# A change to a kernel

A Trainium2 kernel in raw Bass. Each change is traced through the code before it is run; then its result is given, and at the end why.

## The inputs

From the reference program:

~~~python
kernel_name = 'mk_macaron_d1_jaxref_r8_10ed35'
~~~

The reference program's inputs, by name, type and shape:

~~~text
L0_attn_x: float32 [8, 512, 128]
L0_attn_ln_w: float32 [128]
L0_attn_ln_b: float32 [128]
L0_attn_tmk: float32 [128]
L0_attn_tmv: float32 [128]
L0_attn_tmr: float32 [128]
L0_attn_decay_w: float32 [128]
L0_attn_Wk: float32 [128, 128]
L0_attn_Wv: float32 [128, 128]
L0_attn_Wr: float32 [128, 128]
L0_attn_Wo: float32 [128, 128]
L0_ffn_wf: float32 [128, 128]
L0_ffn_uf: float32 [128, 128]
L0_ffn_bf: float32 [128]
L0_ffn_wi: float32 [128, 128]
L0_ffn_ui: float32 [128, 128]
L0_ffn_bi: float32 [128]
L0_ffn_wc: float32 [128, 128]
L0_ffn_uc: float32 [128, 128]
L0_ffn_bc: float32 [128]
L0_ffn_wo: float32 [128, 128]
L0_ffn_uo: float32 [128, 128]
L0_ffn_bo: float32 [128]
L0_ffn_in_c: float32 [128]
~~~

## The kernel

This version passes the check below.

~~~python
from contextlib import ExitStack
import concourse.bass as bass
from concourse import mybir
F32 = mybir.dt.float32
F32R = mybir.dt.float32r
ALU = mybir.AluOpType
ACT = mybir.ActivationFunctionType
P = 128
T = 8
N = 512
NT = N // P
HALF = N // 2
EPS = 1e-5
WEIGHTS = ["wi", "wc", "wf", "wo", "ui", "uc", "uf", "uo", "Wk", "Wv", "Wr", "Wo"]
VECTORS = ["bi", "bc", "bf", "bo", "in_c", "decay_w", "ln_w", "ln_b", "tmk", "tmv", "tmr"]
GATES = 3
def macaron_kernel(nc, x, out, weights, vectors):
    ctx = ExitStack()
    with ctx:
        def sb(name, shape, dt=F32):
            return ctx.enter_context(nc.sbuf_tensor(name, shape, dt))
        def sem(name):
            return ctx.enter_context(nc.semaphore(name))
        X = sb("X", [P, T, NT, P])
        H = sb("H", [P, T, N])
        w_t = sb("w_t", [P, len(WEIGHTS), P])
        wx_hi, wx_lo = sb("wx_hi", [P, 4, P], F32R), sb("wx_lo", [P, 4, P], F32R)
        wc_hi, wc_lo = sb("wc_hi", [P, 4, P], F32R), sb("wc_lo", [P, 4, P], F32R)
        mix = sb("mix", [P, 6, P])
        mix_hi, mix_lo = sb("mix_hi", [P, 6, P], F32R), sb("mix_lo", [P, 6, P], F32R)
        v_cols = sb("v_cols", [P, len(VECTORS)])
        tm_cols = sb("tm_cols", [P, 6])
        decay = sb("decay", [P, 1])
        start_bias = sb("start_bias", [P, GATES])
        ident = sb("ident", [P, P])
        minus_half = sb("minus_half", [P, NT])
        bn = sb("bn", [P, 3, 2, NT, 6])
        mv = sb("mv", [P, 3, 2, NT, 2])
        sc = sb("sc", [P, 3, 2, 8, NT])
        y_rows = sb("y_rows", [P, 2, NT, P])
        x_hi, x_lo = sb("x_hi", [P, T, N], F32R), sb("x_lo", [P, T, N], F32R)
        gate = sb("gate", [P, GATES, N])
        ig, fc, c = sb("ig", [P, N]), sb("fc", [P, N]), sb("c", [P, N])
        c_hi, c_lo = sb("c_hi", [P, N], F32R), sb("c_lo", [P, N], F32R)
        x1 = sb("x1", [P, 2, NT, P])
        z_rows = sb("z_rows", [P, 2, NT, P])
        res = sb("res", [P, 2, NT, P])
        a = sb("a", [P, N])
        a_hi, a_lo = sb("a_hi", [P, 2, N + 2], F32R), sb("a_lo", [P, 2, N + 2], F32R)
        k_sb, kv, s_sb = sb("k_sb", [P, N]), sb("kv", [P, N]), sb("s_sb", [P, N])
        r_sb, ro = sb("r_sb", [P, N]), sb("ro", [P, N])
        bank = [ctx.enter_context(nc.psum_tensor(f"bank{i}", [P, N], F32)) for i in range(8)]
        ps_t0 = bank[0:2]
        ps_t = bank[0]
        ps_h = bank[1:8] + bank[5:6]
        ps_half = [bank[2:5], bank[5:8]]
        ps_k, ps_v, ps_r, ps_o = bank[1], bank[2], bank[3], bank[4]
        ps_gate = bank[5:8]
        ps_last = bank[1:5] + bank[0:1] + bank[5:8]
        S = {}
        def s(name):
            if name not in S:
                S[name] = sem(name)
            return S[name]
        V = {n: v_cols[:, i:i + 1] for i, n in enumerate(VECTORS)}
        gate_bias = [V["bi"], V["bc"], V["bf"]]
        def bias(t, g):
            return start_bias[:, g:g + 1] if isinstance(t, int) and t == 0 else gate_bias[g]
        gate_fn = [ACT.Sigmoid, ACT.Tanh, ACT.Sigmoid]
        def wait(eng, name, value):
            if isinstance(value, int) and value <= 0:
                return
            eng.wait_ge(s(name), value)
        def run_slots(eng, slot, first, loop_from, loop_to, last):
            for i in range(first, loop_from):
                slot(i, i % 2)
            if loop_to > loop_from:
                assert (loop_to - loop_from) % 2 == 0 and loop_from % 2 == 0
                if LOOPS:
                    with eng.Fori(loop_from, loop_to - 1, 2) as i:
                        slot(i, 0)
                        slot(i + 1, 1)
                else:
                    for i in range(loop_from, loop_to):
                        slot(i, i % 2)
            for i in range(loop_to, last):
                slot(i, i % 2)
        def flat(tile):
            return tile.rearrange("p n d -> p (n d)")
        block = ctx.enter_context(nc.Block())
        def load_weights(eng, group):
            eng.dma_start(w_t[:, 4 * group:4 * group + 4], weights[:, 4 * group:4 * group + 4]).then_inc(s(f"w{group}_loaded"), 16)
        @block.sync
        def _(sp):
            sp.dma_start(X[:, 0], x[0]).then_inc(s("x0_loaded"), 16)
            load_weights(sp, 0)
            sp.dma_start(X[:, 1], x[1]).then_inc(s("x1_loaded"), 16)
            for t in range(2, T):
                sp.dma_start(X[:, t], x[t]).then_inc(s(f"x{t}_loaded"), 16)
            load_weights(sp, 2)
            for t in range(T):
                sp.wait_ge(s("out_ready"), t + 1)
                sp.dma_start(out[t], X[:, t]).then_inc(s("stored"), 16)
            sp.wait_ge(s("stored"), 16 * T)
        @block.scalar
        def _(act):
            sc_e = nc.scalar
            act.dma_start(v_cols[:], vectors).then_inc(s("v_loaded"), 16)
            load_weights(act, 1)
            def normalise(dst, src, ln, par, scale_at, bias_at, done, tiles=range(NT)):
                for n in tiles:
                    i = sc_e.activation(dst[:, n], src[:, n], ACT.Identity,
                                        scale=sc[:, ln, par, scale_at, n:n + 1], bias=sc[:, ln, par, bias_at, n:n + 1])
                if n == NT - 1 or done == "y2":
                    i.then_inc(s(done), 1)
            act.wait_ge(s("v_loaded"), 16)
            sc_e.activation(decay[:], V["decay_w"], ACT.Sigmoid).then_inc(s("decay_ready"), 1)
            act.wait_ge(s("w1_loaded"), 16)
            sc_e.activation(flat(wc_hi[:]), flat(w_t[:, 4:8]), ACT.Copy).then_inc(s("wc_hi"), 1)
            def y0(t, par, tiles=range(NT)):
                if isinstance(t, int) and t >= T:
                    return
                wait(act, "sc0", t + 1)
                wait(act, "t0", t - 1)
                normalise(y_rows[:, par], X[:, t], 0, par, 1, 3, "y0", tiles)
            def hi0(t, par):
                if isinstance(t, int) and t >= T:
                    return
                wait(act, "t0", t + 1)
                sc_e.activation(x_hi[:, t], ps_t0[par][:], ACT.Copy).then_inc(s("x0_hi"), 1)
            y0(0, 0)
            hi0(0, 0)
            y0(1, 1)
            hi0(1, 1)
            act.wait_ge(s("start_bias"), 1)
            def slot0(t, par):
                for hf in range(2):
                    cols = slice(hf * HALF, (hf + 1) * HALF)
                    for g in range(GATES):
                        wait(act, f"gate1_mm{hf}", GATES * t + g + 1)
                        wait(act, f"ig1_{hf}" if g < 2 else f"fc1_{hf}", t)
                        sc_e.activation(gate[:, g, cols], ps_half[hf][g][:, :HALF], gate_fn[g],
                                        bias=bias(t, g)).then_inc(s(f"gate1_{hf}"), 1)
                    if isinstance(t, int) and t == 0:
                        if hf == 1:
                            y0(2, 0)
                            y0(3, 1)
                            hi0(2, 0)
                    else:
                        if hf == 0:
                            hi0(t + 2, par)
                        y0(t + 3, 1 - par, range(2 * hf, 2 * hf + 2))
            run_slots(act, slot0, 0, 2, T - 4, T)
            def tanh1(t):
                wait(act, "h1_mm", t + 1)
                sc_e.activation(H[:, t], ps_h[t][:], ACT.Tanh, bias=V["bo"]).then_inc(s("h1"), 1)
            def z1(t, par, tiles=range(NT)):
                wait(act, "sc1", t + 1)
                wait(act, "t1", t - 1)
                normalise(z_rows[:, par], x1[:, par], 1, par, 1, 3, "z1", tiles)
            def a1(t, par):
                wait(act, "t1", t + 1)
                wait(act, "a_lo", t)
                wait(act, "r_mm", t - 1)
                ps = ps_t if isinstance(t, int) and t == 0 else ps_r
                sc_e.activation(a[:], ps[:], ACT.Identity, scale=V["ln_w"], bias=V["ln_b"]).then_inc(s("a"), 1)
                sc_e.activation(a_hi[:, par, 2:], ps[:], ACT.Identity, scale=V["ln_w"], bias=V["ln_b"]).then_inc(s("a_hi"), 1)
            for t in range(4):
                tanh1(t)
            z1(0, 0)
            tanh1(4)
            a1(0, 0)
            tanh1(5)
            def slot1(t, par):
                tp, qpar = t - 1, 1 - par
                now = not (isinstance(t, int) and t >= T)
                nxt = not (isinstance(t, int) and t + 1 >= T)
                before = not (isinstance(t, int) and t < 1)
                if nxt and before:
                    z1(t + 1, qpar, range(NT // 2))
                if now:
                    wait(act, "k_mm", t + 1)
                    wait(act, "kv", t)
                    sc_e.activation(k_sb[:], ps_k[:], ACT.Copy).then_inc(s("k"), 1)
                if nxt:
                    z1(t + 1, qpar, range(NT // 2, NT) if before else range(NT))
                if before:
                    wait(act, "sc2", tp + 1)
                    wait(act, "t2", tp - 1)
                    normalise(y_rows[:, qpar], X[:, tp], 2, qpar, 1, 3, "y2", range(NT) if now else range(NT // 2))
                if now:
                    wait(act, "r_mm", t + 1)
                    wait(act, "ro", t)
                    sc_e.activation(r_sb[:], ps_r[:], ACT.Sigmoid).then_inc(s("r"), 1)
                if not before:
                    tanh1(6)
                if before:
                    wait(act, "t2", tp + 1)
                    sc_e.activation(x_hi[:, tp], ps_t[:], ACT.Copy).then_inc(s("x2_hi"), 1)
                if nxt:
                    a1(t + 1, qpar)
                if before:
                    for g in range(GATES):
                        wait(act, "gate2_mm", GATES * tp + g + 1)
                        wait(act, "ig2" if g < 2 else "fc2", tp)
                        sc_e.activation(gate[:, g], ps_gate[g][:], gate_fn[g],
                                        bias=bias(tp, g)).then_inc(s("gate2"), 1)
                if not before:
                    tanh1(7)
            run_slots(act, slot1, 0, 2, 6, T + 1)
            for t in range(T):
                wait(act, "h2_mm", t + 1)
                sc_e.activation(H[:, t], ps_last[t][:], ACT.Tanh, bias=V["bo"]).then_inc(s("h2"), 1)
        @block.gpsimd
        def _(pool):
            g_e = nc.gpsimd
            g_e.memset(ident[:], 0.0).then_inc(s("pool_init"), 1)
            g_e.memset(minus_half[:], -0.5).then_inc(s("pool_init"), 1)
            pool.wait_ge(s("pool_init"), 2)
            g_e.affine_select(out=ident[:], in_=ident[:], compare_op=ALU.not_equal, fill=1.0,
                              base=0, pattern=[[-1, P]], channel_multiplier=1).then_inc(s("ident_ready"), 1)
            def chain(ops, own, t, done_at):
                for n, op in enumerate(ops):
                    i = op()
                    if n + 1 in done_at:
                        i.then_inc(s(done_at[n + 1]), 1)
                        if n + 1 < len(ops):
                            wait(pool, done_at[n + 1], t + 1)
                    else:
                        i.then_inc(s(own), 1)
                        wait(pool, own, (len(ops) - len(done_at)) * t + n + 1 - sum(d <= n for d in done_at))
            def scalars(ln, t, par, own, done, used):
                mean, var = mv[:, ln, par, :, 0], mv[:, ln, par, :, 1]
                q = [sc[:, ln, par, i] for i in range(8)]
                wait(pool, used, t - 1)
                by, plus = (1.0 + EPS, EPS * EPS) if ln == 1 else (1.0, EPS)
                ops = [
                    lambda: g_e.tensor_scalar(q[0], var, by, plus, ALU.mult, ALU.add),
                    lambda: g_e.tensor_tensor(q[1], q[0], minus_half[:], ALU.pow),
                    lambda: g_e.tensor_scalar(q[2], mean, -1.0, 0.0, ALU.mult, ALU.add),
                    lambda: g_e.tensor_tensor(q[3], q[2], q[1], ALU.mult),
                ]
                if ln == 1:
                    ops += [
                        lambda: g_e.tensor_scalar(q[4], var, 1.0, EPS, ALU.mult, ALU.add),
                        lambda: g_e.tensor_tensor(q[7], q[4], minus_half[:], ALU.pow),
                        lambda: g_e.tensor_tensor(q[6], q[2], q[7], ALU.mult),
                        lambda: g_e.tensor_scalar(q[5], q[7], 1.0, 1.0, ALU.mult, ALU.add),
                    ]
                chain(ops, own, t, {4: done, 8: "sc1b"} if ln == 1 else {4: done})
            def sc0(t, par):
                if isinstance(t, int) and t >= T:
                    return
                wait(pool, "mv0", t + 1)
                scalars(0, t, par, "own0", "sc0", "y0")
            for t in range(3):
                sc0(t, t % 2)
            def mix_part(t):
                if t in (1, 2, 3):
                    j = t - 1
                    for prev in range(2):
                        i = g_e.tensor_scalar(mix[:, 2 * j + prev], w_t[:, 8 + j], tm_cols[:, 2 * j + prev:2 * j + prev + 1],
                                              0.0, ALU.mult, ALU.add)
                    if j == 2:
                        i.then_inc(s("mix_ready"), 1)
                if t == 5:
                    g_e.tensor_scalar(flat(mix_hi[:]), flat(mix[:]), 1.0, 0.0, ALU.mult, ALU.add).then_inc(s("mix_hi"), 1)
                if t == 6:
                    pool.wait_ge(s("mix_hi"), 1)
                    g_e.tensor_tensor(flat(mix_lo[:]), flat(mix[:]), flat(mix_hi[:]).bitcast(F32), ALU.subtract).then_inc(s("mix_lo"), 1)
            pool.wait_ge(s("w2_loaded"), 16)
            pool.wait_ge(s("tm_ready"), 1)
            def slot0(t, par):
                if t == 5:
                    pool.wait_ge(s("mix_ready"), 1)
                for hf in range(2):
                    cols = slice(hf * HALF, (hf + 1) * HALF)
                    wait(pool, f"gate1_{hf}", GATES * t + 2)
                    wait(pool, f"c1_{hf}", t)
                    g_e.tensor_tensor(ig[:, cols], gate[:, 0, cols], gate[:, 1, cols],
                                      ALU.mult).then_inc(s(f"ig1_{hf}"), 1)
                    if hf == 0 and t == 0:
                        sc0(3, 1)
                    if hf == (1 if t == 0 else 0):
                        sc0(t + 4, par)
                mix_part(t)
            run_slots(pool, slot0, 0, 2, 2, T)
            def res1(t, par):
                wait(pool, "sc1b", t + 1)
                wait(pool, "x2", t - 1)
                for n in range(NT):
                    i = g_e.tensor_scalar(res[:, par, n], x1[:, par, n], sc[:, 1, par, 5, n:n + 1],
                                          sc[:, 1, par, 6, n:n + 1], ALU.mult, ALU.add)
                i.then_inc(s("res1"), 1)
            def sc1(t, par):
                wait(pool, "mv1", t + 1)
                scalars(1, t, par, "own1", "sc1", "z1")
            sc1(0, 0)
            res1(0, 0)
            sc1(1, 1)
            def slot1(t, par):
                tp, qpar = t - 1, 1 - par
                nxt = not (isinstance(t, int) and t + 1 >= T)
                nxt2 = not (isinstance(t, int) and t + 2 >= T)
                before = not (isinstance(t, int) and t < 1)
                if before:
                    wait(pool, "mv2", tp + 1)
                    scalars(2, tp, qpar, "own2", "sc2", "y2")
                if isinstance(t, int) and t == T:
                    wait(pool, "sc2", T)
                    wait(pool, "t2", tp - 1)
                    for n in range(NT // 2, NT):
                        i = g_e.tensor_scalar(y_rows[:, qpar, n], X[:, tp, n], sc[:, 2, qpar, 1, n:n + 1],
                                              sc[:, 2, qpar, 3, n:n + 1], ALU.mult, ALU.add)
                    i.then_inc(s("y2_rest"), 1)
                if nxt:
                    res1(t + 1, qpar)
                if nxt2:
                    sc1(t + 2, par)
                if before and not (isinstance(t, int) and tp >= T - 2):
                    wait(pool, "gate2", GATES * tp + 2)
                    wait(pool, "c2", tp)
                    g_e.tensor_tensor(ig[:], gate[:, 0], gate[:, 1], ALU.mult).then_inc(s("ig2"), 1)
            run_slots(pool, slot1, 0, 2, 6, T + 1)
        @block.vector
        def _(dve):
            v_e = nc.vector
            def stats(src, ln, t, par, own, done, used):
                wait(dve, used, t - 1)
                for n in range(NT):
                    i = v_e.bn_stats(bn[:, ln, par, n], src[:, n])
                i.then_inc(s(own), 1)
                wait(dve, own, t + 1)
                for n in range(NT):
                    i = v_e.bn_aggr(mv[:, ln, par, n], bn[:, ln, par, n])
                i.then_inc(s(done), 1)
            def bn_part(src, ln, par, n, own):
                i = v_e.bn_stats(bn[:, ln, par, n], src[:, n])
                if n == NT - 1:
                    i.then_inc(s(own), 1)
            def aggregate_part(ln, par, n, done):
                i = v_e.bn_aggr(mv[:, ln, par, n], bn[:, ln, par, n])
                if n == NT - 1:
                    i.then_inc(s(done), 1)
            def stats0(t, par):
                if isinstance(t, int) and t >= T:
                    return
                wait(dve, f"x{t}_loaded", 16)
                stats(X[:, t], 0, t, par, "bn0", "mv0", "sc0")
            def lo0(t, par):
                if isinstance(t, int) and t >= T:
                    return
                wait(dve, "x0_hi", t + 1)
                v_e.tensor_tensor(x_lo[:, t], ps_t0[par][:], x_hi[:, t].bitcast(F32),
                                  ALU.subtract).then_inc(s("x0_lo"), 1)
            v_e.memset(ig[:], 0.0)
            v_e.memset(a_hi[:, :, 0:2].bitcast(F32), 0.0)
            v_e.memset(a_lo[:, :, 0:2].bitcast(F32), 0.0).then_inc(s("pad_ready"), 1)
            stats0(0, 0)
            stats0(1, 1)
            dve.wait_ge(s("v_loaded"), 16)
            dve.wait_ge(s("w0_loaded"), 16)
            v_e.tensor_copy(flat(wx_hi[:]), flat(w_t[:, 0:4])).then_inc(s("wx_hi"), 1)
            dve.wait_ge(s("wx_hi"), 1)
            v_e.tensor_tensor(flat(wx_lo[:]), flat(w_t[:, 0:4]), flat(wx_hi[:]).bitcast(F32), ALU.subtract).then_inc(s("wx_ready"), 1)
            dve.wait_ge(s("wc_hi"), 1)
            v_e.tensor_tensor(flat(wc_lo[:]), flat(w_t[:, 4:8]), flat(wc_hi[:]).bitcast(F32), ALU.subtract).then_inc(s("wc_ready"), 1)
            for j, name in enumerate(("tmk", "tmv", "tmr")):
                v_e.tensor_copy(tm_cols[:, 2 * j:2 * j + 1], V[name])
                i = v_e.tensor_scalar(tm_cols[:, 2 * j + 1:2 * j + 2], V[name], -1.0, 1.0, ALU.mult, ALU.add)
            i.then_inc(s("tm_ready"), 1)
            stats0(2, 0)
            dve.wait_ge(s("start_mm"), 1)
            v_e.tensor_tensor(start_bias[:], ps_t0[1][:, 0:GATES], v_cols[:, 0:GATES], ALU.add).then_inc(s("start_bias"), 1)
            lo0(0, 0)
            stats0(3, 1)
            lo0(1, 1)
            stats0(4, 0)
            def forget(t, cols):
                if isinstance(t, int) and t == 0:
                    return v_e.tensor_scalar(fc[:, cols], gate[:, 2, cols], V["in_c"], 0.0, ALU.mult, ALU.add)
                return v_e.tensor_tensor(fc[:, cols], gate[:, 2, cols], c[:, cols], ALU.mult)
            def slot0(t, par):
                ahead = not (isinstance(t, int) and t + 5 >= T)
                for hf in range(2):
                    cols = slice(hf * HALF, (hf + 1) * HALF)
                    def between(n):
                        if ahead and hf == 0:
                            bn_part(X[:, t + 5], 0, 1 - par, n, "bn0")
                        elif ahead and n < 2:
                            wait(dve, "sc0", t + 4)
                            aggregate_part(0, 1 - par, 2 * n, "mv0")
                            aggregate_part(0, 1 - par, 2 * n + 1, "mv0")
                    if ahead:
                        if hf == 0:
                            wait(dve, f"x{t + 5}_loaded", 16)
                        else:
                            wait(dve, "bn0", t + 6)
                    wait(dve, f"gate1_{hf}", GATES * (t + 1))
                    forget(t, cols).then_inc(s(f"fc1_{hf}"), 1)
                    between(0)
                    wait(dve, f"fc1_{hf}", t + 1)
                    wait(dve, f"ig1_{hf}", t + 1)
                    v_e.tensor_tensor(c[:, cols], fc[:, cols], ig[:, cols], ALU.add).then_inc(s(f"c1_{hf}"), 1)
                    between(1)
                    wait(dve, f"c1_{hf}", t + 1)
                    v_e.tensor_copy(c_hi[:, cols], c[:, cols]).then_inc(s(f"c1_hi{hf}"), 1)
                    between(2)
                    wait(dve, f"c1_hi{hf}", t + 1)
                    v_e.tensor_tensor(c_lo[:, cols], c[:, cols], c_hi[:, cols].bitcast(F32),
                                      ALU.subtract).then_inc(s(f"c1_lo{hf}"), 1)
                    between(3)
                    if hf == 0 and not (isinstance(t, int) and t == 0):
                        lo0(t + 2, par)
                if isinstance(t, int) and t == 0:
                    lo0(2, 0)
            run_slots(dve, slot0, 0, 2, 2, T)
            def front1(t, par):
                wait(dve, "th", t + 1)
                wait(dve, "res1", t - 1)
                wait(dve, "z1", t - 1)
                v_e.scalar_tensor_tensor(out=flat(x1[:, par]), in0=ps_t[:], scalar=0.5, in1=flat(X[:, t]),
                                         op0=ALU.mult, op1=ALU.add).then_inc(s("x1"), 1)
            def stats1(t, par):
                wait(dve, "x1", t + 1)
                stats(x1[:, par], 1, t, par, "bn1", "mv1", "sc1b")
            def low_a(t, par):
                wait(dve, "a_hi", t + 1)
                wait(dve, "r_mm", t - 1)
                v_e.tensor_tensor(a_lo[:, par, 2:], a[:], a_hi[:, par, 2:].bitcast(F32), ALU.subtract).then_inc(s("a_lo"), 1)
            front1(0, 0)
            stats1(0, 0)
            front1(1, 1)
            stats1(1, 1)
            low_a(0, 0)
            def c_new(t):
                wait(dve, "fc2", t + 1)
                wait(dve, "ig2", t + 1)
                v_e.tensor_tensor(c[:], fc[:], ig[:], ALU.add).then_inc(s("c2"), 1)
            def c_high(t):
                wait(dve, "c2", t + 1)
                if isinstance(t, int) and t == 0:
                    wait(dve, "h1_mm", T)
                v_e.tensor_copy(c_hi[:], c[:]).then_inc(s("c2_hi"), 1)
            def c_rest(t):
                wait(dve, "c2_hi", t + 1)
                v_e.tensor_tensor(c_lo[:], c[:], c_hi[:].bitcast(F32), ALU.subtract).then_inc(s("c2_lo"), 1)
            def slot1(t, par):
                tp, qpar = t - 1, 1 - par
                now = not (isinstance(t, int) and t >= T)
                nxt = not (isinstance(t, int) and t + 1 >= T)
                nxt2 = not (isinstance(t, int) and t + 2 >= T)
                before = not (isinstance(t, int) and t < 1)
                before2 = not (isinstance(t, int) and t < 2)
                if before2:
                    c_new(t - 2)
                    c_high(t - 2)
                    if not now:
                        c_rest(t - 2)
                if now:
                    wait(dve, "k", t + 1)
                    wait(dve, "v_mm", t + 1)
                    v_e.tensor_tensor(kv[:], ps_v[:], k_sb[:], ALU.mult).then_inc(s("kv"), 1)
                    wait(dve, "kv", t + 1)
                    wait(dve, "o_mm", t)
                    v_e.tensor_tensor_scan(s_sb[:], decay[:, 0:1].to_broadcast([P, N]), kv[:], 0.0,
                                           ALU.mult, ALU.add).then_inc(s("scan"), 1)
                    if before2:
                        c_rest(t - 2)
                if nxt2:
                    front1(t + 2, par)
                    stats1(t + 2, par)
                if now:
                    wait(dve, "o_mm", t + 1)
                    wait(dve, "r", t + 1)
                    wait(dve, "t3", t)
                    v_e.tensor_tensor(ro[:], ps_o[:], r_sb[:], ALU.mult).then_inc(s("ro"), 1)
                if before:
                    wait(dve, "x2_hi", tp + 1)
                    v_e.tensor_tensor(x_lo[:, tp], ps_t[:], x_hi[:, tp].bitcast(F32), ALU.subtract).then_inc(s("x2_lo"), 1)
                if nxt:
                    low_a(t + 1, qpar)
                if now:
                    wait(dve, "t3", t + 1)
                    wait(dve, "res1", t + 1)
                    v_e.tensor_tensor(flat(X[:, t]), ps_o[:], flat(res[:, par]), ALU.add).then_inc(s("x2"), 1)
                    wait(dve, "sc2", t - 1)
                    wait(dve, "x2", t + 1)
                    for n in range(NT):
                        bn_part(X[:, t], 2, par, n, "bn2")
                    wait(dve, "bn2", t + 1)
                    for n in range(NT):
                        aggregate_part(2, par, n, "mv2")
                if before:
                    if isinstance(t, int) and tp >= T - 2:
                        wait(dve, "gate2", GATES * tp + 2)
                        v_e.tensor_tensor(ig[:], gate[:, 0], gate[:, 1], ALU.mult).then_inc(s("ig2"), 1)
                    wait(dve, "gate2", GATES * (tp + 1))
                    forget(tp, slice(0, N)).then_inc(s("fc2"), 1)
            run_slots(dve, slot1, 0, 2, 6, T + 1)
            c_new(T - 1)
            c_high(T - 1)
            c_rest(T - 1)
            for t in range(T):
                wait(dve, "th2", t + 1)
                v_e.scalar_tensor_tensor(out=flat(X[:, t]), in0=ps_last[t][:], scalar=0.5, in1=flat(X[:, t]),
                                         op0=ALU.mult, op1=ALU.add).then_inc(s("out_ready"), 1)
        @block.tensor
        def _(pe):
            t_e = nc.tensor
            def product3(dst, w_hi, w_lo, r_hi, r_lo, start, stop):
                t_e.matmul(dst, w_hi, r_hi, start=start, stop=False)
                t_e.matmul(dst, w_lo, r_hi, start=False, stop=False)
                return t_e.matmul(dst, w_hi, r_lo, start=False, stop=stop)
            def transpose4(dst, src):
                for n in range(NT):
                    i = t_e.transpose(dst[:, n * P:(n + 1) * P], src[:, n], ident[:])
                return i
            pe.wait_ge(s("ident_ready"), 1)
            def t0(t, par):
                if isinstance(t, int) and t >= T:
                    return
                wait(pe, "y0", t + 1)
                wait(pe, "x0_lo", t - 1)
                if isinstance(t, int) and t == 1:
                    wait(pe, "start_bias", 1)
                transpose4(ps_t0[par], y_rows[:, par]).then_inc(s("t0"), 1)
            pe.wait_ge(s("pad_ready"), 1)
            for n in range(4):
                t_e.matmul(ps_half[1][2][:], ident[:], ig[:], start=True, stop=True)
            t0(0, 0)
            pe.wait_ge(s("w1_loaded"), 16)
            pe.wait_ge(s("v_loaded"), 16)
            for g in range(GATES):
                i = t_e.matmul(ps_t0[1][:, g:g + 1], w_t[:, 4 + g], V["in_c"], start=True, stop=True)
            i.then_inc(s("start_mm"), 1)
            t_e.matmul(ps_half[1][2][:], ident[:], ig[:], start=True, stop=True)
            t0(1, 1)
            pe.wait_ge(s("wx_ready"), 1)
            def slot0(t, par):
                wait(pe, "x0_lo", t + 1)
                first = isinstance(t, int) and t == 0
                for hf in range(2):
                    cols = slice(hf * HALF, (hf + 1) * HALF)
                    for g in range(GATES):
                        wait(pe, f"gate1_{hf}", GATES * (t - 1) + g + 1 if not isinstance(t, int) or t else 0)
                        i = product3(ps_half[hf][g][:, :HALF], wx_hi[:, g], wx_lo[:, g], x_hi[:, t, cols], x_lo[:, t, cols],
                                     True, first)
                        if isinstance(t, int) and t == 1 and hf == 0 and g == GATES - 1:
                            t0(2, 0)
                        if first:
                            i.then_inc(s(f"gate1_mm{hf}"), 1)
                    wait(pe, f"c1_lo{hf}", t)
                    for g in range(0 if first else GATES):
                        product3(ps_half[hf][g][:, :HALF], wc_hi[:, g], wc_lo[:, g], c_hi[:, cols], c_lo[:, cols],
                                 False, True).then_inc(s(f"gate1_mm{hf}"), 1)
                    if hf == 0 and not first:
                        t0(t + 2, par)
                if first:
                    pe.wait_ge(s("wc_ready"), 1)
            run_slots(pe, slot0, 0, 2, T - 2, T)
            def out1_x(t):
                if t == T - 1:
                    wait(pe, "h1", t - 2)
                product3(ps_h[t][:], wx_hi[:, 3], wx_lo[:, 3], x_hi[:, t], x_lo[:, t], True, False)
            def out1_c(t):
                product3(ps_h[t][:], wc_hi[:, 3], wc_lo[:, 3], c_hi[:], c_lo[:], False, True).then_inc(s("h1_mm"), 1)
            def th(t):
                wait(pe, "h1", t + 1)
                if isinstance(t, int) and t < 4:
                    wait(pe, "x1", t)
                    if t == 2:
                        wait(pe, "a_hi", 1)
                else:
                    wait(pe, "x2_lo", t - 3)
                transpose4(ps_t, H[:, t].rearrange("p (n d) -> p n d", n=NT)).then_inc(s("th"), 1)
            pe.wait_ge(s("gate1_0"), GATES * T)
            for t in range(3):
                out1_x(t)
            pe.wait_ge(s("c1_lo0"), T)
            pe.wait_ge(s("c1_lo1"), T)
            out1_c(0)
            out1_c(1)
            th(0)
            out1_c(2)
            th(1)
            pe.wait_ge(s("gate1_1"), GATES * T)
            for t in range(3, 6):
                out1_x(t)
                out1_c(t)
            def t1(t, par):
                wait(pe, "z1", t + 1)
                if isinstance(t, int) and t == 0:
                    wait(pe, "x1", 2)
                else:
                    wait(pe, "r", t)
                ps = ps_t if isinstance(t, int) and t == 0 else ps_r
                transpose4(ps, z_rows[:, par]).then_inc(s("t1"), 1)
            def mixed(dst, j, par, done):
                row, prev = slice(2, N + 2), slice(1, N + 1)
                product3(dst, mix_hi[:, 2 * j], mix_lo[:, 2 * j], a_hi[:, par, row], a_lo[:, par, row], True, False)
                product3(dst, mix_hi[:, 2 * j + 1], mix_lo[:, 2 * j + 1], a_hi[:, par, prev], a_lo[:, par, prev],
                         False, True).then_inc(s(done), 1)
            t1(0, 0)
            pe.wait_ge(s("pad_ready"), 1)
            pe.wait_ge(s("mix_lo"), 1)
            th(2)
            pe.wait_ge(s("h1"), 4)
            def attention_rows(t):
                wait(pe, "ro", t + 1)
                transpose4(ps_o, ro.rearrange("p (n d) -> p n d", n=NT)).then_inc(s("t3"), 1)
            def slot1(t, par):
                tp, qpar = t - 1, 1 - par
                now = not (isinstance(t, int) and t >= T)
                nxt = not (isinstance(t, int) and t + 1 >= T)
                nxt2 = not (isinstance(t, int) and t + 2 >= T)
                before = not (isinstance(t, int) and t < 1)
                if now:
                    wait(pe, "a_lo", t + 1)
                    wait(pe, "k", t)
                    mixed(ps_k[:], 0, par, "k_mm")
                    wait(pe, "kv", t)
                    mixed(ps_v[:], 1, par, "v_mm")
                    mixed(ps_r[:], 2, par, "r_mm")
                    if isinstance(t, int) and t == 0:
                        out1_x(6)
                    elif nxt2:
                        th(t + 2)
                    wait(pe, "scan", t + 1)
                    wait(pe, "x2", t)
                    t_e.matmul(ps_o[:], w_t[:, 11], s_sb[:], start=True, stop=True).then_inc(s("o_mm"), 1)
                if before:
                    if not now:
                        for n in range(3):
                            out2_x(n)
                    wait(pe, "y2", tp + 1)
                    if not now:
                        wait(pe, "y2_rest", 1)
                    if nxt2:
                        wait(pe, "x1", t + 3)
                    else:
                        wait(pe, "x2_lo", tp)
                    transpose4(ps_t, y_rows[:, qpar]).then_inc(s("t2"), 1)
                    if not now:
                        out2_x(3)
                if nxt:
                    t1(t + 1, qpar)
                if isinstance(t, int) and t == 0:
                    out1_c(6)
                if before:
                    wait(pe, "c2_lo", tp)
                    for g in range(0 if isinstance(t, int) and tp == 0 else GATES):
                        if isinstance(t, int) and t == T - 1 and g == 1:
                            attention_rows(t)
                        wait(pe, "gate2", GATES * (tp - 1) + g + 1 if not isinstance(t, int) or tp else 0)
                        product3(ps_gate[g][:], wc_hi[:, g], wc_lo[:, g], c_hi[:], c_lo[:], True, False)
                if now and not (isinstance(t, int) and t == T - 1):
                    attention_rows(t)
                if isinstance(t, int) and t == 0:
                    out1_x(7)
                    out1_c(7)
                if before:
                    wait(pe, "x2_lo", tp + 1)
                    for g in range(GATES):
                        product3(ps_gate[g][:], wx_hi[:, g], wx_lo[:, g], x_hi[:, tp], x_lo[:, tp],
                                 isinstance(t, int) and tp == 0, True)\
                            .then_inc(s("gate2_mm"), 1)
            def out2_x(t):
                product3(ps_last[t][:], wx_hi[:, 3], wx_lo[:, 3], x_hi[:, t], x_lo[:, t], True, False)
            run_slots(pe, slot1, 0, 2, 6, T + 1)
            out2_x(4)
            for g in range(GATES):
                wait(pe, "gate2", GATES * (T - 1) + g + 1)
                out2_x(5 + g)
            def out2_c(t, parts):
                if 0 in parts:
                    t_e.matmul(ps_last[t][:], wc_hi[:, 3], c_hi[:], start=False, stop=False)
                    t_e.matmul(ps_last[t][:], wc_lo[:, 3], c_hi[:], start=False, stop=False)
                if 1 in parts:
                    t_e.matmul(ps_last[t][:], wc_hi[:, 3], c_lo[:], start=False, stop=True).then_inc(s("h2_mm"), 1)
            pe.wait_ge(s("c2_hi"), T)
            out2_c(0, [0])
            out2_c(1, [0])
            pe.wait_ge(s("c2_lo"), T)
            out2_c(0, [1])
            out2_c(1, [1])
            for t in range(T):
                if t + 2 < T:
                    out2_c(t + 2, [0, 1])
                wait(pe, "h2", t + 1)
                transpose4(ps_last[t], H[:, t].rearrange("p (n d) -> p n d", n=NT)).then_inc(s("th2"), 1)
LOOPS = False
_WEIGHTS = {"wi": "L0_ffn_wi", "wc": "L0_ffn_wc", "wf": "L0_ffn_wf", "wo": "L0_ffn_wo",
            "ui": "L0_ffn_ui", "uc": "L0_ffn_uc", "uf": "L0_ffn_uf", "uo": "L0_ffn_uo",
            "Wk": "L0_attn_Wk", "Wv": "L0_attn_Wv", "Wr": "L0_attn_Wr", "Wo": "L0_attn_Wo"}
_VECTORS = {"bi": "L0_ffn_bi", "bc": "L0_ffn_bc", "bf": "L0_ffn_bf", "bo": "L0_ffn_bo", "in_c": "L0_ffn_in_c",
            "decay_w": "L0_attn_decay_w", "ln_w": "L0_attn_ln_w", "ln_b": "L0_attn_ln_b",
            "tmk": "L0_attn_tmk", "tmv": "L0_attn_tmv", "tmr": "L0_attn_tmr"}
def kernel(**inputs):
    import numpy as np
    import concourse.bacc as bacc
    from concourse.bass_utils import run_bass_kernel_spmd
    nc = bacc.Bacc("TRN2", target_bir_lowering=False, num_devices=1)
    arrays = {}
    def dram(name, array):
        arrays[name] = np.ascontiguousarray(array)
        return nc.dram_tensor(name, arrays[name].shape, mybir.dt.from_np(arrays[name].dtype), kind="ExternalInput").ap()
    x = dram("x", inputs["L0_attn_x"].reshape(T, NT, P, P).transpose(0, 2, 1, 3))
    weights = dram("weights", np.stack([inputs[_WEIGHTS[k]] for k in WEIGHTS]).transpose(2, 0, 1))
    vectors = dram("vectors", np.stack([inputs[_VECTORS[k]] for k in VECTORS], axis=1))
    out = nc.dram_tensor("out", (T, P, NT, P), F32, kind="ExternalOutput").ap()
    macaron_kernel(nc, x, out, weights, vectors)
    r = run_bass_kernel_spmd(nc, [arrays], core_ids=[0])
    return np.ascontiguousarray(r.results[0]["out"].transpose(0, 2, 1, 3)).reshape(T, N, P)
~~~

## The check

Each version is built for the chip and then run in the instruction-level simulator with its race detector on. The run must end, and the outputs must be finite and agree with the reference within bounds. A version can fail by a data race, a semaphore race, a deadlock, NaN or inf, wrong values, a read of memory that it has not written, or a refusal by the build. The simulator fills memory that was never written with NaN and refuses most reads of bytes that still belong to an earlier tile.

## Change 1, to the kernel above

~~~diff
--- before.py
+++ after.py
@@ -107,11 +107,11 @@
             sc_e = nc.scalar
             act.dma_start(v_cols[:], vectors).then_inc(s("v_loaded"), 16)
             load_weights(act, 1)
-            def normalise(dst, src, ln, par, scale_at, bias_at, done, tiles=range(NT)):
+            def normalise(dst, src, ln, par, scale_at, bias_at, done, tiles=range(NT), shared=False):
                 for n in tiles:
                     i = sc_e.activation(dst[:, n], src[:, n], ACT.Identity,
                                         scale=sc[:, ln, par, scale_at, n:n + 1], bias=sc[:, ln, par, bias_at, n:n + 1])
-                if n == NT - 1 or done == "y2":
+                if n == NT - 1 or shared:
                     i.then_inc(s(done), 1)
             act.wait_ge(s("v_loaded"), 16)
             sc_e.activation(decay[:], V["decay_w"], ACT.Sigmoid).then_inc(s("decay_ready"), 1)
@@ -122,16 +122,15 @@
                     return
                 wait(act, "sc0", t + 1)
                 wait(act, "t0", t - 1)
-                normalise(y_rows[:, par], X[:, t], 0, par, 1, 3, "y0", tiles)
+                normalise(y_rows[:, par], X[:, t], 0, par, 1, 3, "y0", tiles, shared=isinstance(t, int) and t == 0)
             def hi0(t, par):
                 if isinstance(t, int) and t >= T:
                     return
                 wait(act, "t0", t + 1)
                 sc_e.activation(x_hi[:, t], ps_t0[par][:], ACT.Copy).then_inc(s("x0_hi"), 1)
-            y0(0, 0)
+            y0(0, 0, range(NT // 2))
             hi0(0, 0)
             y0(1, 1)
-            hi0(1, 1)
             act.wait_ge(s("start_bias"), 1)
             def slot0(t, par):
                 for hf in range(2):
@@ -142,7 +141,9 @@
                         sc_e.activation(gate[:, g, cols], ps_half[hf][g][:, :HALF], gate_fn[g],
                                         bias=bias(t, g)).then_inc(s(f"gate1_{hf}"), 1)
                     if isinstance(t, int) and t == 0:
-                        if hf == 1:
+                        if hf == 0:
+                            hi0(1, 1)
+                        else:
                             y0(2, 0)
                             y0(3, 1)
                             hi0(2, 0)
@@ -157,17 +158,19 @@
             def z1(t, par, tiles=range(NT)):
                 wait(act, "sc1", t + 1)
                 wait(act, "t1", t - 1)
-                normalise(z_rows[:, par], x1[:, par], 1, par, 1, 3, "z1", tiles)
+                normalise(z_rows[:, par], x1[:, par], 1, par, 1, 3, "z1", tiles, shared=isinstance(t, int) and t == 0)
             def a1(t, par):
                 wait(act, "t1", t + 1)
                 wait(act, "a_lo", t)
                 wait(act, "r_mm", t - 1)
                 ps = ps_t if isinstance(t, int) and t == 0 else ps_r
                 sc_e.activation(a[:], ps[:], ACT.Identity, scale=V["ln_w"], bias=V["ln_b"]).then_inc(s("a"), 1)
+                if isinstance(t, int) and t == 0:
+                    return
                 sc_e.activation(a_hi[:, par, 2:], ps[:], ACT.Identity, scale=V["ln_w"], bias=V["ln_b"]).then_inc(s("a_hi"), 1)
             for t in range(4):
                 tanh1(t)
-            z1(0, 0)
+            z1(0, 0, range(NT // 2))
             tanh1(4)
             a1(0, 0)
             tanh1(5)
@@ -187,7 +190,8 @@
                 if before:
                     wait(act, "sc2", tp + 1)
                     wait(act, "t2", tp - 1)
-                    normalise(y_rows[:, qpar], X[:, tp], 2, qpar, 1, 3, "y2", range(NT) if now else range(NT // 2))
+                    normalise(y_rows[:, qpar], X[:, tp], 2, qpar, 1, 3, "y2", range(NT) if now else range(NT // 2),
+                              shared=not now)
                 if now:
                     wait(act, "r_mm", t + 1)
                     wait(act, "ro", t)
@@ -347,6 +351,11 @@
                     return
                 wait(dve, f"x{t}_loaded", 16)
                 stats(X[:, t], 0, t, par, "bn0", "mv0", "sc0")
+            def normalise_rest(dst, src, ln):
+                for n in range(NT // 2, NT):
+                    i = v_e.tensor_scalar(dst[:, n], src[:, n], sc[:, ln, 0, 1, n:n + 1], sc[:, ln, 0, 3, n:n + 1],
+                                          ALU.mult, ALU.add)
+                return i
             def lo0(t, par):
                 if isinstance(t, int) and t >= T:
                     return
@@ -359,20 +368,22 @@
             stats0(0, 0)
             stats0(1, 1)
             dve.wait_ge(s("v_loaded"), 16)
+            dve.wait_ge(s("sc0"), 1)
+            normalise_rest(y_rows[:, 0], X[:, 0], 0).then_inc(s("y0_rest"), 1)
             dve.wait_ge(s("w0_loaded"), 16)
             v_e.tensor_copy(flat(wx_hi[:]), flat(w_t[:, 0:4])).then_inc(s("wx_hi"), 1)
             dve.wait_ge(s("wx_hi"), 1)
             v_e.tensor_tensor(flat(wx_lo[:]), flat(w_t[:, 0:4]), flat(wx_hi[:]).bitcast(F32), ALU.subtract).then_inc(s("wx_ready"), 1)
+            lo0(0, 0)
+            dve.wait_ge(s("start_mm"), 1)
+            v_e.tensor_tensor(start_bias[:], ps_t0[1][:, 0:GATES], v_cols[:, 0:GATES], ALU.add).then_inc(s("start_bias"), 1)
+            stats0(2, 0)
             dve.wait_ge(s("wc_hi"), 1)
             v_e.tensor_tensor(flat(wc_lo[:]), flat(w_t[:, 4:8]), flat(wc_hi[:]).bitcast(F32), ALU.subtract).then_inc(s("wc_ready"), 1)
             for j, name in enumerate(("tmk", "tmv", "tmr")):
                 v_e.tensor_copy(tm_cols[:, 2 * j:2 * j + 1], V[name])
                 i = v_e.tensor_scalar(tm_cols[:, 2 * j + 1:2 * j + 2], V[name], -1.0, 1.0, ALU.mult, ALU.add)
             i.then_inc(s("tm_ready"), 1)
-            stats0(2, 0)
-            dve.wait_ge(s("start_mm"), 1)
-            v_e.tensor_tensor(start_bias[:], ps_t0[1][:, 0:GATES], v_cols[:, 0:GATES], ALU.add).then_inc(s("start_bias"), 1)
-            lo0(0, 0)
             stats0(3, 1)
             lo0(1, 1)
             stats0(4, 0)
@@ -432,6 +443,11 @@
             stats1(0, 0)
             front1(1, 1)
             stats1(1, 1)
+            dve.wait_ge(s("sc1"), 1)
+            normalise_rest(z_rows[:, 0], x1[:, 0], 1).then_inc(s("z1_rest"), 1)
+            dve.wait_ge(s("t1"), 1)
+            v_e.tensor_scalar(a_hi[:, 0, 2:], ps_t[:], V["ln_w"], V["ln_b"], ALU.mult, ALU.add).then_inc(s("a_hi"), 1)
+            dve.wait_ge(s("a"), 1)
             low_a(0, 0)
             def c_new(t):
                 wait(dve, "fc2", t + 1)
@@ -465,10 +481,11 @@
                     wait(dve, "o_mm", t)
                     v_e.tensor_tensor_scan(s_sb[:], decay[:, 0:1].to_broadcast([P, N]), kv[:], 0.0,
                                            ALU.mult, ALU.add).then_inc(s("scan"), 1)
-                    if before2:
-                        c_rest(t - 2)
                 if nxt2:
                     front1(t + 2, par)
+                if now and before2:
+                    c_rest(t - 2)
+                if nxt2:
                     stats1(t + 2, par)
                 if now:
                     wait(dve, "o_mm", t + 1)
@@ -521,12 +538,14 @@
                 if isinstance(t, int) and t >= T:
                     return
                 wait(pe, "y0", t + 1)
+                if isinstance(t, int) and t == 0:
+                    wait(pe, "y0_rest", 1)
                 wait(pe, "x0_lo", t - 1)
                 if isinstance(t, int) and t == 1:
                     wait(pe, "start_bias", 1)
                 transpose4(ps_t0[par], y_rows[:, par]).then_inc(s("t0"), 1)
             pe.wait_ge(s("pad_ready"), 1)
-            for n in range(4):
+            for n in range(WARM):
                 t_e.matmul(ps_half[1][2][:], ident[:], ig[:], start=True, stop=True)
             t0(0, 0)
             pe.wait_ge(s("w1_loaded"), 16)
@@ -535,7 +554,6 @@
                 i = t_e.matmul(ps_t0[1][:, g:g + 1], w_t[:, 4 + g], V["in_c"], start=True, stop=True)
             i.then_inc(s("start_mm"), 1)
             t_e.matmul(ps_half[1][2][:], ident[:], ig[:], start=True, stop=True)
-            t0(1, 1)
             pe.wait_ge(s("wx_ready"), 1)
             def slot0(t, par):
                 wait(pe, "x0_lo", t + 1)
@@ -554,8 +572,8 @@
                     for g in range(0 if first else GATES):
                         product3(ps_half[hf][g][:, :HALF], wc_hi[:, g], wc_lo[:, g], c_hi[:, cols], c_lo[:, cols],
                                  False, True).then_inc(s(f"gate1_mm{hf}"), 1)
-                    if hf == 0 and not first:
-                        t0(t + 2, par)
+                    if hf == 0:
+                        t0(1, 1) if first else t0(t + 2, par)
                 if first:
                     pe.wait_ge(s("wc_ready"), 1)
             run_slots(pe, slot0, 0, 2, T - 2, T)
@@ -571,6 +589,7 @@
                     wait(pe, "x1", t)
                     if t == 2:
                         wait(pe, "a_hi", 1)
+                        wait(pe, "a", 1)
                 else:
                     wait(pe, "x2_lo", t - 3)
                 transpose4(ps_t, H[:, t].rearrange("p (n d) -> p n d", n=NT)).then_inc(s("th"), 1)
@@ -591,6 +610,7 @@
             def t1(t, par):
                 wait(pe, "z1", t + 1)
                 if isinstance(t, int) and t == 0:
+                    wait(pe, "z1_rest", 1)
                     wait(pe, "x1", 2)
                 else:
                     wait(pe, "r", t)
@@ -690,6 +710,7 @@
                 wait(pe, "h2", t + 1)
                 transpose4(ps_last[t], H[:, t].rearrange("p (n d) -> p n d", n=NT)).then_inc(s("th2"), 1)
 LOOPS = False
+WARM = 3
 _WEIGHTS = {"wi": "L0_ffn_wi", "wc": "L0_ffn_wc", "wf": "L0_ffn_wf", "wo": "L0_ffn_wo",
             "ui": "L0_ffn_ui", "uc": "L0_ffn_uc", "uf": "L0_ffn_uf", "uo": "L0_ffn_uo",
             "Wk": "L0_attn_Wk", "Wv": "L0_attn_Wv", "Wr": "L0_attn_Wr", "Wo": "L0_attn_Wo"}
~~~

### Trace

1. The hunks in order.
   - `normalise` gains `shared`, which replaces the `done == "y2"` test.
   - ACT `y0(0)` is cut to tiles 0-1, and `hi0(1,1)` moves into `slot0(0)`, hf 0.
   - `z1` passes `shared` at t=0. `a1(0)` drops its `a_hi` write. `z1(0)` is cut to tiles 0-1.
   - `y2` passes `shared=not now`.
   - DVE gains `normalise_rest`, with semaphore `y0_rest`. `lo0(0,0)`, the start bias and `stats0(2,0)` move earlier.
   - DVE gains the z rest (`z1_rest`) and an `a_hi` write from bank 0, then waits on `a`.
   - `c_rest` moves behind `front1`.
   - PE waits on `y0_rest`, `z1_rest` and `a`. `t0(1,1)` moves into `slot0(0)`. `WARM` is 3.

2. `normalise` counts. `y0(0,0,range(2))` has `shared` true, so y0=1; y0(1) gives 2. Later half calls, such as t=4 with tiles 0-1, have `shared` false and increment only at n=3. z1(0) gives 1. For y2, a full range increments at n=3, and the last half increments through `shared=not now`. The totals are as before.

3. Is `y_rows[:,0]` complete before the transpose? DVE waits `sc0>=1`, writes tiles 2-3 and increments `y0_rest`. PE waits `y0>=1` and `y0_rest>=1`. X[:,0] is behind the `x0_loaded` wait in `stats0(0,0)`. The next writer is ACT `y0(2,0)`, which waits `t0>=1`, so the tile is covered.

4. DVE is a new reader of `sc[:,0,0,1]` and `sc[:,0,0,3]`. Pool `sc0(2)` rewrites them after `mv0>=3` and `y0>=1`. The third `mv0` comes from `stats0(2,0)`, which sits after `normalise_rest` on the strict-FIFO DVE queue. The `mv0` wait therefore covers the DVE reads, and `y0` covers ACT's.

5. Could the start-up order deadlock?
   - DVE: stats0(0), stats0(1), sc0>=1, rest, wx, then lo0(0), which needs x0_hi>=1.
   - ACT hi0(0) needs t0=1; PE t0(0) needs y0, y0_rest, ident and pad, all available.
   - DVE then needs start_mm, which PE issues after `w1_loaded` and `v_loaded`.
   - Pool sc0(1) runs meanwhile, sc0(2) follows stats0(2), and then `tm_ready` is met.

   The start-up has no cycle.

6. First slot0 trip. PE waits x0_lo>=1, writes banks 2-4, then runs `t0(1,1)` with y0>=2 and start_bias>=1 into bank 1. It then writes banks 5-7. ACT does three gates, then `hi0(1,1)` on t0>=2, giving x0_hi=2. DVE `lo0(1,1)` gives x0_lo=2. PE slot0(1) waits for exactly 2. ACT's hf-1 part does y0(2) (sc0>=3) and y0(3) (sc0>=4). Pool `sc0(3)` follows its hf-0 product and needs mv0>=4, which DVE supplies before `lo0(1,1)`. `hi0(2,0)` then needs t0=3; PE supplies it in slot0(1) at g=2 on y0>=3. No cycle appears here either.

7. Bank 1 in that trip: the start matmuls write columns 0-2, DVE reads them after `start_mm`, and PE overwrites after `start_bias`. `hi0(1,1)` then reads on t0>=2 and `lo0(1,1)` on x0_hi>=2. Every pair has a wait. `wc_lo` is ready before c is used, through `pe.wait_ge(s("wc_ready"), 1)`.

8. Middle slot0 trip, t=4: `t0(t + 2, par)` runs for `not first`, as before. Last trip: t0(9) returns at `t >= T`. Counts match.

9. z rest. DVE waits sc1>=1; Pool `sc1(0,0)` needs only mv1>=1. It reads x1[:,0] after `x1` was waited in `stats1(0,0)`. PE `t1(0)` waits z1, z1_rest and x1>=2. Pool `sc1(2)` overwrites `sc[:,1,0]` only on mv1>=3, after this read in DVE order. `z1(2)` rewrites z_rows[:,0] on t1>=1. `front1(2)` overwrites x1[:,0] from DVE itself, behind the `a_hi>=1` wait of `low_a(0)`, whose increment is on a DVE instruction later than this read. All covered.

10. `a_hi` now has two incrementing engines: DVE for t=0 and ACT for t>=1. Can ACT's second increment meet a wait for 1? `a1(1)` waits `a_lo>=1`, issued by `low_a(0)` behind `a_hi>=1`. The order is fixed and no ambiguity remains. `low_a(0)` subtracts ACT's `a` from DVE's rounding, so the pair still sums to `a`.

11. Operand legality of the new write: one PSUM tensor input, two fp32 `[P,1]` scalars, and an F32R SBUF output of N columns at offset 2. DVE may read PSUM. Nothing here is refused.

12. Who touches bank 0 after `t1=1`? `a1(0)` on ACT has `wait(act, "t1", t + 1)`; its `a_lo` and `r_mm` waits are zero or less. It then reads `ps[:]`, where `ps` is `ps_t`, into `a`. DVE has `dve.wait_ge(s("t1"), 1)`, then `v_e.tensor_scalar(a_hi[:, 0, 2:], ps_t[:], ...)`. Both are released by the same PE increment.

13. Does some other line order them? `dve.wait_ge(s("a"), 1)` stands after the DVE read, so it protects only `low_a`. ACT waits on nothing from DVE between z1(0) and `a1(0)` beyond t1. `tanh1(4)` precedes `a1(0)` on ACT but orders nothing with DVE. Both are 512-column reads over all four quadrants of bank 0, free to overlap. Both only read, so the bytes are not altered. The Trainium skill's page "PSUM — Partial Sum Buffer" nevertheless counts a ScalarE read with a VectorE read of one bank and quadrant as a collision, with wrong data returned. Before the change, both reads were on ACT. Elsewhere the second reader waits for the first: `lo0` on x0_hi, the x_lo write on x2_hi.

14. PE's next write of bank 0, `th(2)`, waits `a_hi>=1` and the added `a>=1`, so write against read is closed.

15. `c_rest` move. At t=2 DVE runs c_new(0), c_high(0), kv, scan, front1(4), c_rest(0). `front1(4)` needs th>=5, issued by PE in the slot's first part, before `wait(pe, "c2_lo", tp)`. PE's transpose t2 needs x1>=5, which front1(4) gives. At t=6 and 7 `nxt2` is false and `c_rest` runs directly. At t=8 it runs early through `if not now`. No cycle, and c2_lo still reaches 8.

16. `WARM = 3` is a module name set before the call; the bank 7 warm-up results are discarded by a later `start=True`.

17. Weighing. Values, counts, slot reuse and progress all close. The one open pair is step 12: unordered ACT and DVE reads of bank 0. A detector that ignores read-read pairs would let the version pass, and the printed lines do not settle that. By the stated bank rule it is a conflict, and it would be the first fault met. The forecast is a PSUM bank conflict, held with moderate confidence.

Verdict before the run: it fails with a data race (chance of passing: 47 in 100).

### Result

The version failed with a data race.

~~~text
PsumBankConflict: PSUM bank conflict (core 0): Activation READ(bank0) and the earlier DVE READ(bank0) both use PSUM bank 0, partitions 0-31, and nothing orders them: the earlier instruction is DVE instruction #172 and engine Activation is only synchronized with DVE instructions through #171.
Prior Instruction I-1300 : DVE TensorScalarPtr wait:S[t1]>=1 out=[dt.float32r@a_hi_set+2:[[1028, 128], [1, 512]]] in=[dt.float32@bank0_set:[[512, 128], [1, 512]], dt.float32@v_cols_set+6:[[11, 128], [1, 1]], dt.float32@v_cols_set+7:[[11, 128], [1, 1]]] op0=AluOpType.mult reverse0=False op1=AluOpType.add reverse1=False apply_transpose=False is_tensor_scalar_addr=False is_scalar_tensor_tensor=False is_tensor_tensor_scan=False negate_second_output=False  update:S[a_hi]++1
Current Instruction I-308 : ACT Activation wait:S[t1]>=1 out=[dt.float32@a_set:[[512, 128], [1, 512]]] in=[dt.float32@bank0_set:[[512, 128], [1, 512]], dt.float32@v_cols_set+7:[[11, 128], [1, 1]], dt.float32@v_cols_set+6:[[11, 128], [1, 1]], 0] func=ActivationFunctionType.Identity  update:S[a]++1
~~~

## Trying a fix

Step 12 found it, and step 13 showed no ordering: I-1300, the DVE `tensor_scalar` (#172), and I-308, ACT's `a1(0)`, both wait only `t1>=1` on bank 0. ACT knows DVE through #171. Moving the `a` wait before the DVE read orders both.

~~~diff
--- before.py
+++ after.py
@@ -446,7 +446,6 @@
             dve.wait_ge(s("sc1"), 1)
             normalise_rest(z_rows[:, 0], x1[:, 0], 1).then_inc(s("z1_rest"), 1)
-            dve.wait_ge(s("t1"), 1)
+            dve.wait_ge(s("a"), 1)
             v_e.tensor_scalar(a_hi[:, 0, 2:], ps_t[:], V["ln_w"], V["ln_b"], ALU.mult, ALU.add).then_inc(s("a_hi"), 1)
-            dve.wait_ge(s("a"), 1)
             low_a(0, 0)
             def c_new(t):
~~~

`a` is incremented when ACT's read completes, and that read already follows `t1>=1`, so DVE then reads finished bank 0 data alone. `a1(0)` needs nothing later from DVE, so no cycle appears. `low_a(0)` still follows `a`, and every semaphore total is unchanged. The remaining risk is a second fault hidden by the first, in the later `c_rest` move or the shared `a_hi` count; both appear ordered by the printed waits. Chance of passing: 90 in 100.

The patched version passed the check.

The run confirms that waiting for `a` before the DVE read clears the conflict, and that the moved `c_rest` and the shared `a_hi` count pass with it; the patched version was not run on a chip. This cures the fault and adds no more order than two reads of one bank need. It gives up the overlap of DVE's `a_hi` read with ACT's read. DVE's work on `a_hi` stays. PE's added `a` wait before `th(2)` is now implied by its `a_hi` wait and could go.

## Why change 1 failed

The rule is in the message and in the Trainium skill's page "PSUM — Partial Sum Buffer": two engines on one bank and quadrant collide, reads against reads included. By that page, a chip whose reads overlap raises `PSUM_COLLISION` and mostly returns wrong data. Before the change, ACT made both reads, one after the other on its own queue. Not run on a chip.

The trace in hindsight. The forecast of the failure was right, and steps 12 and 13 decided it. One sentence of step 10 is reversed: `low_a(0)` computes `a[:]` minus `a_hi`, so it subtracts DVE's rounding from ACT's `a`, and only that order lets the pair sum to `a`; the verdict did not rest on it. The recounts hold: `y0` reaches 2 after `y0(0)` and `y0(1)`, `c2_lo` still reaches 8, and `front1(4)` needs `th>=5`, which PE issues before its `c2_lo` wait. The result settles the doubt of step 17 about a detector that might ignore two reads: it reports `READ(bank0)` against `READ(bank0)`. The pass of the patched version, which keeps the moved `t0(1,1)`, `normalise_rest` and `c_rest`, agrees with the closings of steps 3 to 9 and 15 in the simulator.

To carry over. When a change moves one of two reads of a PSUM bank and quadrant to another engine, check that one read is ordered after the completion of the other, directly or through waits on a third engine. A shared wait on the producer leaves ScalarE and VectorE reads of the same bank and quadrant unordered, and that counts as a conflict although neither writes the bank.
